# A change to a kernel

A Trainium2 kernel in Tile for eight cores. Each change is traced through the code before it is run; then its result is given, and at the end why.

## The inputs

From the reference program:

~~~python
kernel_name = 'mk_adj_ffn_d1_adj_r2_d6138a'
_drawn_inputs = setup_float32
def setup_float32(seed: int=0):
    np.random.seed(seed)
    _w = jnp.asarray
    def _rec_inputs():
        import jax
        import jax.numpy as jnp
        _gk = jax.random.key(0)
        x = -0.0005207 + 1.001 * jax.random.normal(jax.random.fold_in(_gk, 1), (4096, 128), jnp.float32)
        _w = (1.0 + jnp.arange(4096, dtype=jnp.float32)) ** (-0.5)
        _w = _w / _w.mean()
        _pij = jnp.clip(0.000976562 * _w[:, None] * _w[None, :], 0.0, 1.0)
        _a = jax.random.uniform(jax.random.fold_in(_gk, 2), (4096, 4096)) < _pij
        _a = jnp.logical_or(_a, jnp.swapaxes(_a, -1, -2))
        _a = jnp.logical_or(_a, jnp.eye(4096, dtype=bool))
        _af = _a.astype(jnp.float32)
        _af = _af * jax.random.uniform(jax.random.fold_in(_gk, 3), (4096, 4096), jnp.float32, 0.05, 2.05)
        adj = _af
        return (x, adj)
    x, adj = _rec_inputs()
    def _L0_gnn_setup():
        import jax, jax.numpy as jnp
        import numpy as np
        N = 4096
        D = 128
        CUTOFF = 1.0
        MU = 1.0
        SIGMA = 0.5
        def sensitivity(r, mu, sigma):
            return jnp.exp(-(1.0 / r - 1.0 / mu) ** 2 / (2.0 * sigma * sigma))
        key = jax.random.key(0)
        k_z, k_d, k_w = jax.random.split(key, 3)
        z = jax.random.normal(k_z, (N, D), dtype=jnp.float32)
        dist_matrix = jax.random.uniform(k_d, (N, N), dtype=jnp.float32) * 2.0 + 0.05
        W = jax.random.normal(k_w, (D, D), dtype=jnp.float32)
        B = jnp.zeros((D,), dtype=jnp.float32)
        return {'z': z, 'dist_matrix': dist_matrix, 'W': W, 'B': B}
    _L0_gnn_all = _L0_gnn_setup()
    _L0_gnn_in = {k: v for k, v in _L0_gnn_all.items() if k in ('W', 'B')}
    del _L0_gnn_all
    def _L0_ffn_setup():
        import jax, jax.numpy as jnp
        import numpy as np
        N_EXPERTS = 8
        TOP_K = 2
        key = jax.random.key(0)
        ks = jax.random.split(key, 5)
        B, T, C, E, H = (8, 1024, 128, 8, 341)
        scale = 1.0 / np.sqrt(C)
        return {'x': jax.random.normal(ks[0], (B, T, C), dtype=jnp.float32), 'router_w': jax.random.normal(ks[1], (E, C), dtype=jnp.float32) * scale, 'w1': jax.random.normal(ks[2], (E, H, C), dtype=jnp.float32) * scale, 'w2': jax.random.normal(ks[3], (E, C, H), dtype=jnp.float32) * (1.0 / np.sqrt(H)), 'w3': jax.random.normal(ks[4], (E, H, C), dtype=jnp.float32) * scale}
    _L0_ffn_all = _L0_ffn_setup()
    _L0_ffn_in = {k: v for k, v in _L0_ffn_all.items() if k in ('router_w', 'w1', 'w2', 'w3')}
    del _L0_ffn_all
    return {'x': x, 'adj': adj, 'L0_gnn_W': _L0_gnn_in['W'], 'L0_gnn_B': _L0_gnn_in['B'], 'L0_ffn_router_w': _L0_ffn_in['router_w'], 'L0_ffn_w1': _L0_ffn_in['w1'], 'L0_ffn_w2': _L0_ffn_in['w2'], 'L0_ffn_w3': _L0_ffn_in['w3']}
def setup_float32(seed=0):
    import zlib
    import numpy as np
    out = dict(_drawn_inputs(seed))
    spreads = {'L0_gnn_B': (0.0, 0.418)}
    factors = {}
    for name, (base, spread) in spreads.items():
        noise = np.random.default_rng([zlib.crc32(name.encode()), seed]).standard_normal(out[name].shape)
        drawn = base * np.exp(spread * noise) if base else spread * noise
        out[name] = jnp.asarray(drawn.astype(out[name].dtype))
    for name, factor in factors.items():
        out[name] = (out[name] * factor).astype(out[name].dtype)
    return out
def setup_inputs():
    return {k: jnp.asarray(v).astype(jnp.bfloat16) for k, v in setup_float32(0).items()}
~~~

## The kernel

This version passes the check below.

~~~python
import math
import concourse.bass as bass
from concourse import mybir
from concourse.masks import make_identity
A = mybir.ActivationFunctionType
O = mybir.AluOpType
X = mybir.AxisListType.X
BF = mybir.dt.bfloat16
F16 = mybir.dt.float16
F32 = mybir.dt.float32
I16 = mybir.dt.int16
EG = mybir.EngineType
PSUM = bass.MemoryType.PSUM
GROUPS = [list(range(8))]
E, H, C = 8, 341, 128
HC = (128, 128, 85)
WSLOT = 2 * H + 3 * C
B0 = 1.0 / 18.03125
A0 = 8.5 * B0
LO_BITS = float(0x3D80)
BIG = 64.0
RT2 = math.sqrt(2.0)
GC = math.sqrt(math.pi) / 2
UNITS = [
    (0, 0, 1024),
    (0, 1024, 1024),
    (0, 2048, 2048),
    (1, 0, 2048),
    (1, 2048, 2048),
    (2, 0, 2048),
    (2, 2048, 2048),
    (3, 0, 2048),
    (3, 2048, 1024),
    (3, 3072, 1024),
]
NU = len(UNITS)
def input_shard_spec():
    m = ("core_a", "core_b", "hbm")
    return {
        "adj": (m, None),
        "x": (m, None),
        "L0_ffn_w1": (m, None, None),
        "L0_ffn_w2": (m, None, None),
        "L0_ffn_w3": (m, None, None),
    }
def kernel(tc, ins, outs):
    nc = tc.nc
    x, adj = ins["x"], ins["adj"]
    out = outs[0]
    V, S, G, T = nc.vector, nc.scalar, nc.gpsimd, nc.tensor
    with (
        tc.sbuf_pool(name="const", bufs=1) as cp,
        tc.sbuf_pool(name="adj", bufs=5) as ap,
        tc.sbuf_pool(name="work", bufs=3) as wp,
        tc.sbuf_pool(name="small", bufs=2) as sp,
        tc.tile_pool(name="psum", bufs=1, space=PSUM) as pp,
    ):
        def bank(nm, tag="t"):
            return pp.tile([128, 512], F32, name=nm, tag=tag, bufs={"t": 5, "acc": 2, "misc": 1}[tag])
        man = tc.manual_schedule(engines={EG.PE, EG.Activation, EG.DVE, EG.Pool})
        man.__enter__()
        xt = cp.tile([128, 4, C], BF, name="xt")
        nc.sync.dma_start(out=xt[:], in_=x[:, :].rearrange("(b p) f -> p b f", p=128))
        adj4 = adj[:, :].rearrange("(p b) j -> b p j", b=4)
        rt = {}
        def load(u):
            b, c0, n = UNITS[u]
            rt[u] = ap.tile([128, n], BF, name=f"r{u}", tag="r")
            nc.sync.dma_start(out=rt[u][:], in_=adj4[b, :, c0 : c0 + n])
        load(0)
        wg = cp.tile([128, C], BF, name="wg")
        S.dma_start(out=wg[:], in_=ins["L0_gnn_W"][:, :])
        bg = cp.tile([128, C], BF, name="bg")
        S.dma_start(out=bg[:], in_=ins["L0_gnn_B"][:].unsqueeze(0).to_broadcast([128, C]))
        w1 = cp.tile([128, 3, C], BF, name="w1")
        w3 = cp.tile([128, 3, C], BF, name="w3")
        w2 = cp.tile([128, H], BF, name="w2")
        rw = cp.tile([8, C], BF, name="rw")
        for u in range(1, 4):
            load(u)
        for wt, nm in ((w1, "L0_ffn_w1"), (w3, "L0_ffn_w3")):
            nc.sync.dma_start(out=wt[:, 0:2, :], in_=ins[nm][0, 0:256, :].rearrange("(k p) c -> p k c", p=128))
            nc.sync.dma_start(out=wt[0:85, 2, :], in_=ins[nm][0, 256:341, :])
        nc.sync.dma_start(out=w2[:], in_=ins["L0_ffn_w2"][0, :, :])
        nc.sync.dma_start(out=rw[:], in_=ins["L0_ffn_router_w"][:, :])
        xr = cp.tile([128, 4, C], BF, name="xr")
        nc.sync.dma_start(out=xr[:], in_=x[:, :].rearrange("(p b) f -> p b f", b=4))
        for u in range(4, len(UNITS)):
            load(u)
        ident = cp.tile([128, 128], BF, name="ident")
        make_identity(nc, ident[:])
        identf = cp.tile([128, 128], F16, name="identf")
        G.tensor_copy(identf[:], ident[:])
        cen = cp.tile([128, 128], BF, name="cen")
        V.tensor_scalar(out=cen[:], in0=ident[:], scalar1=-1.0 / C, scalar2=None, op0=O.add)
        zeros = cp.tile([1, 512], BF, name="zeros")
        G.memset(zeros[:], 0.0)
        na0 = cp.tile([128, 1], F32, name="na0")
        G.memset(na0[:], -A0)
        mhalf = cp.tile([128, 4], F32, name="mhalf")
        G.memset(mhalf[:], -0.5)
        epst = cp.tile([128, 1], F32, name="epst")
        G.memset(epst[:], 1e-5)
        warm = cp.tile([128, 1], F32, name="warm")
        S.activation(warm[:], epst[:], A.Derivative_Erf)
        mine = cp.tile([128, 4, C], BF, name="mine")
        msg = cp.tile([128, 8, 4, C], BF, name="msg")
        wmine = cp.tile([128, WSLOT], BF, name="wmine")
        wall = cp.tile([128, 8, WSLOT], BF, name="wall")
        allo = cp.tile([128, 8, 4, C], BF, name="allo")
        G.memset(wmine[:, 2 * H + 2 * C :], 0.0)
        ccm = tc.collective(replica_groups=GROUPS, shared_outs=[msg[:], wall[:], allo[:]], sems=3)
        cc = ccm.__enter__()
        mv = cp.tile([128, 4, 2], F32, name="mv")
        for b in range(4):
            st = sp.tile([128, V.BN_STATS_DIM], F32, tag="st")
            V.bn_stats(out=st[:], in_=xt[:, b, :])
            V.bn_aggr(out=mv[:, b, :], in_=st[:])
        ve1 = cp.tile([128, 4], F32, name="ve1")
        G.tensor_scalar(out=ve1[:], in0=mv[:, :, 1], scalar1=1.0, scalar2=1e-5, op0=O.mult, op1=O.add)
        rs1 = cp.tile([128, 4], F32, name="rs1")
        G.tensor_tensor(out=rs1[:], in0=ve1[:], in1=mhalf[:], op=O.pow)
        wcp = bank("wcp", "misc")
        T.matmul(wcp[:, 0:C], cen[:], wg[:], start=True, stop=True)
        wc = cp.tile([128, C], BF, name="wc")
        S.copy(wc[:], wcp[:, 0:C])
        xp = bank("xp")
        xpb = xp[:].bitcast(BF)[:, 0:512]
        for b in range(4):
            T.transpose(xpb[:, b * 128 : (b + 1) * 128], xt[:, b, :], ident[:])
        xtT = cp.tile([128, 512], BF, name="xtT")
        S.copy(xtT[:], xpb)
        mp = bank("mp")
        for b in range(4):
            T.matmul(mp[:, b * C : (b + 1) * C], xtT[:, b * 128 : (b + 1) * 128], wc[:], start=True, stop=True)
        y0s, ts, gs, ms, y1s = {}, {}, {}, {}, {}
        def st_t(u):
            st_y0(u)
            st_t2(u)
        def st_y0(u):
            b, c0, n = UNITS[u]
            r = rt[u]
            y0s[u] = wp.tile([128, n], BF, name=f"y0_{u}", tag="y0")
            V.tensor_scalar(
                out=y0s[u][:].bitcast(I16), in0=r[:].bitcast(I16), scalar1=LO_BITS, scalar2=-1.0, op0=O.max, op1=O.mult
            )
        def st_t2(u):
            b, c0, n = UNITS[u]
            ts[u] = wp.tile([128, n], F16, name=f"t_{u}", tag="t")
            V.tensor_tensor(out=ts[u][:], in0=rt[u][:], in1=y0s[u][:], op=O.mult)
        def st_g(u):
            n = UNITS[u][2]
            h = n // 2
            gs[u] = wp.tile([128, n], F16, name=f"g_{u}", tag="g")
            y1s[u] = wp.tile([128, n], F16, name=f"y1_{u}", tag="y1", bufs=4)
            S.activation(gs[u][:, 0:h], ts[u][:, 0:h], A.Identity, bias=na0[:], scale=-B0)
            G.tensor_scalar(out=gs[u][:, h:n], in0=ts[u][:, h:n], scalar1=-B0, scalar2=-A0, op0=O.mult, op1=O.add)
            if n == 2048:
                G.tensor_tensor(out=y1s[u][:, h:n], in0=gs[u][:, h:n], in1=y0s[u][:, h:n], op=O.mult)
        def st_y(u):
            n = UNITS[u][2]
            h = n // 2 if n == 2048 else n
            V.tensor_tensor(out=y1s[u][:, 0:h], in0=gs[u][:, 0:h], in1=y0s[u][:, 0:h], op=O.mult)
        def st_m(u):
            n = UNITS[u][2]
            ms[u] = wp.tile([128, n], BF, name=f"m_{u}", tag="m", bufs=4)
            V.tensor_scalar(out=ms[u][:], in0=rt[u][:], scalar1=1.0, scalar2=BIG, op0=O.is_ge, op1=O.mult)
        wTs = {}
        def st_T(u, qs=None):
            b, c0, n = UNITS[u]
            for q in range(n // 512) if qs is None else qs:
                tp = bank(f"tp{u}_{q}")
                for j in range(4):
                    s = slice(q * 512 + j * 128, q * 512 + (j + 1) * 128)
                    d = tp[:, j * 128 : (j + 1) * 128]
                    T.matmul(d, y1s[u][:, s], identf[:], start=True, stop=False)
                    T.matmul(d, ms[u][:, s], ident[:], start=False, stop=True)
                wT = cp.tile([128, 512], BF, name=f"wT{u}_{q}")
                S.activation(wT[:], tp[:], A.Derivative_Erf, bias=-RT2, scale=RT2)
                wTs[b, c0 // 512 + q] = wT
        def st_main(u):
            b, c0, n = UNITS[u]
            for q in range(n // 512):
                main(b, c0 // 512 + q)
        accs = {}
        def main(b, k):
            if k == 0:
                accs[b] = bank(f"acc{b}", "acc")
            for j in range(4):
                T.matmul(
                    accs[b][:, 0:C], wTs[b, k][:, j * 128 : (j + 1) * 128], msg[:, k, j, :],
                    start=k == 0 and j == 0, stop=k == 7 and j == 3,
                )
        x2 = cp.tile([128, 4, C], F32, name="x2")
        xn = cp.tile([128, 4, C], BF, name="xn")
        xT = cp.tile([128, 4, 128], BF, name="xT")
        lg = cp.tile([128, 4, 8], F32, name="lg")
        rwT = cp.tile([128, 8], BF, name="rwT")
        mv2, rs2 = {}, {}
        def ln2a(b):
            V.scalar_tensor_tensor(
                out=x2[:, b, :], in0=accs[b][:, 0:C], scalar=GC, in1=xr[:, b, :], op0=O.mult, op1=O.add
            )
            st = sp.tile([128, V.BN_STATS_DIM], F32, tag="st")
            V.bn_stats(out=st[:], in_=x2[:, b, :])
            mv2[b] = cp.tile([128, 2], F32, name=f"mv2_{b}")
            V.bn_aggr(out=mv2[b][:], in_=st[:])
            ve = sp.tile([128, 1], F32, tag="ve")
            G.tensor_scalar(out=ve[:], in0=mv2[b][:, 1:2], scalar1=1.0, scalar2=1e-5, op0=O.mult, op1=O.add)
            rs2[b] = cp.tile([128, 1], F32, name=f"rs2_{b}")
            G.tensor_tensor(out=rs2[b][:], in0=ve[:], in1=mhalf[:, 0:1], op=O.pow)
        def ln2b(b):
            V.tensor_scalar(
                out=xn[:, b, :], in0=x2[:, b, :], scalar1=mv2[b][:, 0:1], scalar2=rs2[b][:], op0=O.subtract, op1=O.mult
            )
        tbs = {}
        def tr(b):
            tbs[b] = bank(f"xnT{b}", "misc")
            tbb = tbs[b][:].bitcast(BF)[:, 0:128]
            T.transpose(tbb, xn[:, b, :], ident[:])
            S.copy(xT[:, b, :], tbb)
        def lgt(b):
            T.matmul(tbs[b][:, 256:264], xT[:, b, :], rwT[:], start=True, stop=True)
            V.tensor_copy(lg[:, b, :], tbs[b][:, 256:264])
        gates = cp.tile([128, 4, 8], BF, name="gates")
        def gate(b0, nb):
            sh = [128, nb, 8]
            bs = slice(b0, b0 + nb)
            top = sp.tile(sh, F32, tag="top")
            for b in range(nb):
                V.max(out=top[:, b, :], in_=lg[:, b0 + b, :])
            d = sp.tile(sh, F32, tag="d")
            V.tensor_tensor(out=d[:], in0=lg[:, bs, :], in1=top[:, :, 0:1].to_broadcast(sh), op=O.subtract)
            mk = sp.tile(sh, F32, tag="mk")
            V.tensor_tensor(out=mk[:], in0=lg[:, bs, :], in1=top[:, :, 1:2].to_broadcast(sh), op=O.is_ge)
            th = sp.tile(sh, F32, tag="th")
            S.activation(th[:], d[:], A.Tanh, scale=0.5)
            yield
            den = sp.tile(sh, F32, tag="den")
            V.tensor_scalar(out=den[:], in0=th[:], scalar1=-1.0, scalar2=1.0, op0=O.mult, op1=O.add)
            rec = sp.tile(sh, F32, tag="rec")
            V.reciprocal(rec[:], den[:])
            ex = sp.tile(sh, F32, tag="ex")
            V.scalar_tensor_tensor(out=ex[:], in0=th[:], scalar=1.0, in1=rec[:], op0=O.add, op1=O.mult)
            ge = sp.tile(sh, F32, tag="ge")
            V.tensor_tensor(out=ge[:], in0=ex[:], in1=mk[:], op=O.mult)
            zs = sp.tile([128, nb], F32, tag="zs")
            V.tensor_reduce(out=zs[:], in_=ex[:], axis=X, op=O.add)
            ss = sp.tile([128, nb], F32, tag="ss")
            V.tensor_reduce(out=ss[:], in_=ge[:], axis=X, op=O.add)
            dn = sp.tile([128, nb], F32, tag="dn")
            V.scalar_tensor_tensor(out=dn[:], in0=zs[:], scalar=1e-9, in1=ss[:], op0=O.mult, op1=O.add)
            rd = sp.tile([128, nb], F32, tag="rd")
            V.reciprocal(rd[:], dn[:])
            V.tensor_tensor(out=gates[:, bs, :], in0=ge[:], in1=rd[:].unsqueeze(2).to_broadcast(sh), op=O.mult)
        fin = cp.tile([128, 4, C], BF, name="fin")
        NA = 384
        xA = xT[:, 0:3, :].rearrange("p b f -> p (b f)")
        GA, XG, SL = {}, {}, {}
        def a_gate(e):
            gp = bank(f"gp{e}", "misc")
            for b in range(3):
                T.matmul(
                    gp[:, b * 128 : (b + 1) * 128], gates[:, b, e : e + 1].to_broadcast([128, 128]), ident[:],
                    start=True, stop=True,
                )
            XG[e] = wp.tile([128, NA], BF, name=f"xg{e}", tag="xg")
            V.tensor_tensor(out=XG[e][:], in0=gp[:, 0:NA], in1=xA, op=O.mult)
        def a_h1(i):
            e, k = divmod(i, 3)
            n, o = HC[k], k * 128
            h1 = bank(f"h1_{i}")
            T.matmul(h1[0:n, 0:NA], wall[:, e, o : o + n], xA, start=True, stop=True)
            s = wp.tile([128, NA], BF, name=f"s_{i}", tag="s", bufs=5)
            S.activation(s[0:n, :], h1[0:n, 0:NA], A.Silu)
            SL[i] = s
        HH = {}
        def a_h3(i):
            e, k = divmod(i, 3)
            n, o = HC[k], H + k * 128
            h3 = bank(f"h3_{i}")
            T.matmul(h3[0:n, 0:NA], wall[:, e, o : o + n], XG[e][:], start=True, stop=True)
            h = wp.tile([128, NA], BF, name=f"h_{i}", tag="h")
            V.tensor_tensor(out=h[0:n, :], in0=h3[0:n, 0:NA], in1=SL[i][0:n, :], op=O.mult)
            HH[i] = h
        def w2s(e, k):
            return wall[0 : HC[k], e, 2 * H + k * C : 2 * H + (k + 1) * C]
        def a_w2(i, y):
            e, k = divmod(i, 3)
            n = HC[k]
            for b in range(3):
                T.matmul(
                    y[:, b * C : (b + 1) * C], HH[i][0:n, b * 128 : (b + 1) * 128], w2s(e, k),
                    start=False, stop=i == 23, skip_group_check=True,
                )
        GB = {}
        def b_gate(q):
            gp = bank(f"gpb{q}", "misc")
            for e in range(4):
                T.matmul(
                    gp[:, e * 128 : (e + 1) * 128], gates[:, 3, q * 4 + e : q * 4 + e + 1].to_broadcast([128, 128]),
                    ident[:], start=True, stop=True,
                )
            GB[q] = cp.tile([128, 4, 128], BF, name=f"xgb{q}")
            V.tensor_tensor(
                out=GB[q][:], in0=gp[:].rearrange("p (e t) -> p e t", e=4),
                in1=xT[:, 3:4, :].to_broadcast([128, 4, 128]), op=O.mult,
            )
        def b_h1(i):
            q, k = divmod(i, 3)
            n, o = HC[k], k * 128
            h1 = bank(f"bh1_{i}")
            for e in range(4):
                T.matmul(h1[0:n, e * 128 : (e + 1) * 128], wall[:, q * 4 + e, o : o + n], xT[:, 3, :], start=True, stop=True)
            s = wp.tile([128, 512], BF, name=f"bs_{i}", tag="bs", bufs=6)
            S.activation(s[0:n, :], h1[0:n, :], A.Silu)
            SL["b", i] = s
        def b_h3(i):
            q, k = divmod(i, 3)
            n, o = HC[k], H + k * 128
            h3 = bank(f"bh3_{i}")
            for e in range(4):
                T.matmul(
                    h3[0:n, e * 128 : (e + 1) * 128], wall[:, q * 4 + e, o : o + n], GB[q][:, e, :], start=True, stop=True
                )
            h = wp.tile([128, 512], BF, name=f"bh_{i}", tag="bh")
            V.tensor_tensor(out=h[0:n, :], in0=h3[0:n, :], in1=SL["b", i][0:n, :], op=O.mult)
            HH["b", i] = h
        def b_w2(i, y):
            q, k = divmod(i, 3)
            n = HC[k]
            for e in range(4):
                T.matmul(
                    y[:, 0:C], HH["b", i][0:n, e * 128 : (e + 1) * 128], w2s(q * 4 + e, k),
                    start=i == 0 and e == 0, stop=i == 5 and e == 3,
                )
        def weights():
            for wt, o in ((w1, 0), (w3, H)):
                tp = bank("wtp")
                tpb = tp[:].bitcast(BF)
                for k, n in enumerate(HC):
                    T.transpose(tpb[:, k * 128 : k * 128 + n], wt[0:n, k, :], ident[0:n, 0:n])
                S.copy(wmine[:, o : o + H], tpb[:, 0:H])
            tp = bank("wtp2")
            tpb = tp[:].bitcast(BF)[:, 0:384].rearrange("p (k c) -> p k c", k=3)
            for k, n in enumerate(HC):
                T.transpose(tpb[0:n, k, :], w2[:, k * 128 : k * 128 + n], ident[:])
            w2o = wmine[:, 2 * H :].rearrange("p (k c) -> p k c", k=3)
            S.copy(w2o[:, 0:2, :], tpb[:, 0:2, :])
            S.copy(w2o[0:85, 2, :], tpb[0:85, 2, :])
            rp = bank("rp", "misc")
            rpb = rp[:].bitcast(BF)[:, 0:8]
            T.transpose(rpb, rw[:], ident[0:8, 0:8])
            S.copy(rwT[:], rpb)
        def bcast(dst, src, sem):
            inc = cc.remote_dma_broadcast_einops(dst, src, remote_sem=sem, repeat="R p f -> S p R f")
            cc.wait_inc(sem, inc, acquire=[dst])
        st_t(0)
        st_g(0)
        st_t(1)
        st_g(1)
        st_m(0)
        st_m(1)
        for b in range(4):
            V.scalar_tensor_tensor(
                out=mine[:, b, :], in0=mp[:, b * C : (b + 1) * C], scalar=rs1[:, b : b + 1], in1=bg[:],
                op0=O.mult, op1=O.add,
            )
        bcast(msg[:].rearrange("p r b f -> p r (b f)"), mine[:].rearrange("p b f -> p (b f)"), cc.sems[0])
        st_y(0)
        st_T(0)
        for u in range(2, NU):
            st_y0(u)
            st_y(u - 1)
            st_t2(u)
            st_g(u)
            st_m(u)
            st_T(u - 1)
            if u == 2:
                weights()
            if u == 3:
                bcast(wall[:], wmine[:], cc.sems[1])
            for v in {5: (0, 1), 6: (2,), 7: (3,), 8: (4,), 9: (5, 6)}.get(u, ()):
                st_main(v)
            if u == 7:
                ln2a(0)
            if u == 8:
                ln2b(0)
            if u == 9:
                tr(0)
                ln2a(1)
        st_y(NU - 1)
        ln2a(2)
        lgt(0)
        st_T(NU - 1)
        ln2b(1)
        tr(1)
        st_main(7)
        st_main(8)
        ln2b(2)
        lgt(1)
        tr(2)
        lgt(2)
        gA = gate(0, 3)
        next(gA)
        for i in range(3):
            a_h1(i)
        st_main(9)
        ln2a(3)
        list(gA)
        man.__exit__(None, None, None)
        yA = bank("yA", "acc")
        T.matmul(yA[:, 0:NA], zeros[:, 0:128], zeros[:, 0:NA], start=True, stop=False, skip_group_check=True)
        a_gate(0)
        ln2b(3)
        tr(3)
        lgt(3)
        for i in range(24):
            if i % 3 == 0 and i // 3 + 1 < 8:
                a_gate(i // 3 + 1)
            if i == 6:
                list(gate(3, 1))
            if i in (15, 18):
                b_gate((i - 15) // 3)
            a_h3(i)
            if i + 3 < 24:
                a_h1(i + 3)
            else:
                b_h1(i + 3 - 24)
            if i >= 1:
                a_w2(i - 1, yA)
        a_w2(23, yA)
        V.tensor_tensor(
            out=fin[:, 0:3, :], in0=yA[:, 0:NA].rearrange("p (b f) -> p b f", b=3), in1=x2[:, 0:3, :], op=O.add
        )
        yB = bank("yB", "acc")
        for i in range(6):
            b_h3(i)
            if i + 3 < 6:
                b_h1(i + 3)
            if i >= 1:
                b_w2(i - 1, yB)
        b_w2(5, yB)
        V.tensor_tensor(out=fin[:, 3, :], in0=yB[:, 0:C], in1=x2[:, 3, :], op=O.add)
        bcast(allo[:].rearrange("p r b f -> p r (b f)"), fin[:].rearrange("p b f -> p (b f)"), cc.sems[2])
        ccm.__exit__(None, None, None)
        outv = out[:, :].rearrange("(c p b) f -> c p b f", p=128, b=4)
        for c in range(8):
            eng = nc.sync if c % 2 else nc.scalar
            eng.dma_start(out=outv[c], in_=allo[:, c, :, :])
~~~

## The check

Each version is built for the chip and then run in the instruction-level simulator with its race detector on. The run must end, and the outputs must be finite and agree with the reference within bounds. A version can fail by a data race, a semaphore race, a deadlock, NaN or inf, wrong values, a read of memory that it has not written, or a refusal by the build. The simulator fills memory that was never written with NaN and refuses most reads of bytes that still belong to an earlier tile. Tile gives a tile its slot at its first write; tiles of one tag take their slots in the order in which the code first writes them, while other ready work may be reordered; a deadlock over slots is found when the kernel is built.

## Change 1, to the kernel above

~~~diff
--- before.py
+++ after.py
@@ -99,6 +99,8 @@
         G.memset(na0[:], -A0)
         mhalf = cp.tile([128, 4], F32, name="mhalf")
         G.memset(mhalf[:], -0.5)
+        half = cp.tile([128, 2, 8], F32, name="half")
+        G.memset(half[:], 0.5)
         epst = cp.tile([128, 1], F32, name="epst")
         G.memset(epst[:], 1e-5)
         warm = cp.tile([128, 1], F32, name="warm")
@@ -223,117 +225,104 @@
             T.matmul(tbs[b][:, 256:264], xT[:, b, :], rwT[:], start=True, stop=True)
             V.tensor_copy(lg[:, b, :], tbs[b][:, 256:264])
         gates = cp.tile([128, 4, 8], BF, name="gates")
-        def gate(b0, nb):
-            sh = [128, nb, 8]
-            bs = slice(b0, b0 + nb)
-            top = sp.tile(sh, F32, tag="top")
-            for b in range(nb):
-                V.max(out=top[:, b, :], in_=lg[:, b0 + b, :])
-            d = sp.tile(sh, F32, tag="d")
-            V.tensor_tensor(out=d[:], in0=lg[:, bs, :], in1=top[:, :, 0:1].to_broadcast(sh), op=O.subtract)
-            mk = sp.tile(sh, F32, tag="mk")
+        sh = [128, 2, 8]
+        def gate(g, by_erf):
+            bs = slice(2 * g, 2 * g + 2)
+            def t(nm, shape=sh):
+                return cp.tile(shape, F32, name=f"{nm}_{g}")
+            top, d, mk, ex, ge = t("top"), t("d"), t("mk"), t("ex"), t("ge")
+            zs, ss, dn, rd = (t(nm, [128, 2]) for nm in ("zs", "ss", "dn", "rd"))
+            for b in range(2):
+                V.max(out=top[:, b, :], in_=lg[:, 2 * g + b, :])
+            hi = top[:, :, 0:1].to_broadcast(sh)
+            if by_erf:
+                V.tensor_tensor(out=d[:], in0=hi, in1=lg[:, bs, :], op=O.subtract)
+                z = t("z")
+                G.tensor_tensor(out=z[:], in0=d[:], in1=half[:], op=O.pow)
+            else:
+                V.tensor_tensor(out=d[:], in0=lg[:, bs, :], in1=hi, op=O.subtract)
+                th = t("th")
+                S.activation(th[:], d[:], A.Tanh, scale=0.5)
             V.tensor_tensor(out=mk[:], in0=lg[:, bs, :], in1=top[:, :, 1:2].to_broadcast(sh), op=O.is_ge)
-            th = sp.tile(sh, F32, tag="th")
-            S.activation(th[:], d[:], A.Tanh, scale=0.5)
             yield
-            den = sp.tile(sh, F32, tag="den")
-            V.tensor_scalar(out=den[:], in0=th[:], scalar1=-1.0, scalar2=1.0, op0=O.mult, op1=O.add)
-            rec = sp.tile(sh, F32, tag="rec")
-            V.reciprocal(rec[:], den[:])
-            ex = sp.tile(sh, F32, tag="ex")
-            V.scalar_tensor_tensor(out=ex[:], in0=th[:], scalar=1.0, in1=rec[:], op0=O.add, op1=O.mult)
-            ge = sp.tile(sh, F32, tag="ge")
+            if by_erf:
+                S.activation(ex[:], z[:], A.Derivative_Erf)
+            else:
+                den, rec = t("den"), t("rec")
+                V.tensor_scalar(out=den[:], in0=th[:], scalar1=-1.0, scalar2=1.0, op0=O.mult, op1=O.add)
+                V.reciprocal(rec[:], den[:])
+                yield
+                V.scalar_tensor_tensor(out=ex[:], in0=th[:], scalar=1.0, in1=rec[:], op0=O.add, op1=O.mult)
+            yield
             V.tensor_tensor(out=ge[:], in0=ex[:], in1=mk[:], op=O.mult)
-            zs = sp.tile([128, nb], F32, tag="zs")
             V.tensor_reduce(out=zs[:], in_=ex[:], axis=X, op=O.add)
-            ss = sp.tile([128, nb], F32, tag="ss")
+            yield
             V.tensor_reduce(out=ss[:], in_=ge[:], axis=X, op=O.add)
-            dn = sp.tile([128, nb], F32, tag="dn")
+            yield
             V.scalar_tensor_tensor(out=dn[:], in0=zs[:], scalar=1e-9, in1=ss[:], op0=O.mult, op1=O.add)
-            rd = sp.tile([128, nb], F32, tag="rd")
             V.reciprocal(rd[:], dn[:])
+            yield
             V.tensor_tensor(out=gates[:, bs, :], in0=ge[:], in1=rd[:].unsqueeze(2).to_broadcast(sh), op=O.mult)
         fin = cp.tile([128, 4, C], BF, name="fin")
-        NA = 384
-        xA = xT[:, 0:3, :].rearrange("p b f -> p (b f)")
-        GA, XG, SL = {}, {}, {}
-        def a_gate(e):
-            gp = bank(f"gp{e}", "misc")
-            for b in range(3):
+        XG, SL, HH, Y = {}, {}, {}, {}
+        def xtg(g):
+            return xT[:, 2 * g : 2 * g + 2, :].rearrange("p b f -> p (b f)")
+        def m_gate(g, q):
+            gp = bank(f"gp{g}_{q}", "misc")
+            for e in range(2):
+                for b in range(2):
+                    o = (e * 2 + b) * 128
+                    T.matmul(
+                        gp[:, o : o + 128],
+                        gates[:, 2 * g + b, 2 * q + e : 2 * q + e + 1].to_broadcast([128, 128]),
+                        ident[:], start=True, stop=True,
+                    )
+            XG[g, q] = wp.tile([128, 2, 256], BF, name=f"xg{g}_{q}", tag="xg")
+            V.tensor_tensor(
+                out=XG[g, q][:], in0=gp[:].rearrange("p (e t) -> p e t", e=2),
+                in1=xtg(g).unsqueeze(1).to_broadcast([128, 2, 256]), op=O.mult,
+            )
+        def m_h1(g, i):
+            q, k = divmod(i, 3)
+            n, o = HC[k], k * 128
+            h1 = bank(f"h1_{g}_{i}")
+            for e in range(2):
                 T.matmul(
-                    gp[:, b * 128 : (b + 1) * 128], gates[:, b, e : e + 1].to_broadcast([128, 128]), ident[:],
+                    h1[0:n, e * 256 : (e + 1) * 256], wall[:, 2 * q + e, o : o + n], xtg(g), start=True, stop=True
+                )
+            s = wp.tile([128, 512], BF, name=f"s_{g}_{i}", tag="s", bufs=5)
+            S.activation(s[0:n, :], h1[0:n, :], A.Silu)
+            SL[g, i] = s
+        def m_h3(g, i):
+            q, k = divmod(i, 3)
+            n, o = HC[k], H + k * 128
+            h3 = bank(f"h3_{g}_{i}")
+            for e in range(2):
+                T.matmul(
+                    h3[0:n, e * 256 : (e + 1) * 256], wall[:, 2 * q + e, o : o + n], XG[g, q][:, e, :],
                     start=True, stop=True,
                 )
-            XG[e] = wp.tile([128, NA], BF, name=f"xg{e}", tag="xg")
-            V.tensor_tensor(out=XG[e][:], in0=gp[:, 0:NA], in1=xA, op=O.mult)
-        def a_h1(i):
-            e, k = divmod(i, 3)
-            n, o = HC[k], k * 128
-            h1 = bank(f"h1_{i}")
-            T.matmul(h1[0:n, 0:NA], wall[:, e, o : o + n], xA, start=True, stop=True)
-            s = wp.tile([128, NA], BF, name=f"s_{i}", tag="s", bufs=5)
-            S.activation(s[0:n, :], h1[0:n, 0:NA], A.Silu)
-            SL[i] = s
-        HH = {}
-        def a_h3(i):
-            e, k = divmod(i, 3)
-            n, o = HC[k], H + k * 128
-            h3 = bank(f"h3_{i}")
-            T.matmul(h3[0:n, 0:NA], wall[:, e, o : o + n], XG[e][:], start=True, stop=True)
-            h = wp.tile([128, NA], BF, name=f"h_{i}", tag="h")
-            V.tensor_tensor(out=h[0:n, :], in0=h3[0:n, 0:NA], in1=SL[i][0:n, :], op=O.mult)
-            HH[i] = h
-        def w2s(e, k):
-            return wall[0 : HC[k], e, 2 * H + k * C : 2 * H + (k + 1) * C]
-        def a_w2(i, y):
-            e, k = divmod(i, 3)
-            n = HC[k]
-            for b in range(3):
-                T.matmul(
-                    y[:, b * C : (b + 1) * C], HH[i][0:n, b * 128 : (b + 1) * 128], w2s(e, k),
-                    start=False, stop=i == 23, skip_group_check=True,
-                )
-        GB = {}
-        def b_gate(q):
-            gp = bank(f"gpb{q}", "misc")
-            for e in range(4):
-                T.matmul(
-                    gp[:, e * 128 : (e + 1) * 128], gates[:, 3, q * 4 + e : q * 4 + e + 1].to_broadcast([128, 128]),
-                    ident[:], start=True, stop=True,
-                )
-            GB[q] = cp.tile([128, 4, 128], BF, name=f"xgb{q}")
-            V.tensor_tensor(
-                out=GB[q][:], in0=gp[:].rearrange("p (e t) -> p e t", e=4),
-                in1=xT[:, 3:4, :].to_broadcast([128, 4, 128]), op=O.mult,
-            )
-        def b_h1(i):
-            q, k = divmod(i, 3)
-            n, o = HC[k], k * 128
-            h1 = bank(f"bh1_{i}")
-            for e in range(4):
-                T.matmul(h1[0:n, e * 128 : (e + 1) * 128], wall[:, q * 4 + e, o : o + n], xT[:, 3, :], start=True, stop=True)
-            s = wp.tile([128, 512], BF, name=f"bs_{i}", tag="bs", bufs=6)
-            S.activation(s[0:n, :], h1[0:n, :], A.Silu)
-            SL["b", i] = s
-        def b_h3(i):
-            q, k = divmod(i, 3)
-            n, o = HC[k], H + k * 128
-            h3 = bank(f"bh3_{i}")
-            for e in range(4):
-                T.matmul(
-                    h3[0:n, e * 128 : (e + 1) * 128], wall[:, q * 4 + e, o : o + n], GB[q][:, e, :], start=True, stop=True
-                )
-            h = wp.tile([128, 512], BF, name=f"bh_{i}", tag="bh")
-            V.tensor_tensor(out=h[0:n, :], in0=h3[0:n, :], in1=SL["b", i][0:n, :], op=O.mult)
-            HH["b", i] = h
-        def b_w2(i, y):
+            h = wp.tile([128, 512], BF, name=f"h_{g}_{i}", tag="h")
+            V.tensor_tensor(out=h[0:n, :], in0=h3[0:n, :], in1=SL[g, i][0:n, :], op=O.mult)
+            HH[g, i] = h
+        def m_w2(g, i):
             q, k = divmod(i, 3)
             n = HC[k]
-            for e in range(4):
-                T.matmul(
-                    y[:, 0:C], HH["b", i][0:n, e * 128 : (e + 1) * 128], w2s(q * 4 + e, k),
-                    start=i == 0 and e == 0, stop=i == 5 and e == 3,
-                )
+            if i == 0:
+                Y[g] = bank(f"y{g}", "acc")
+                T.matmul(Y[g][:, 0:256], zeros[:, 0:128], zeros[:, 0:256], start=True, stop=False, skip_group_check=True)
+            for e in range(2):
+                for b in range(2):
+                    T.matmul(
+                        Y[g][:, b * C : (b + 1) * C], HH[g, i][0:n, e * 256 + b * 128 : e * 256 + (b + 1) * 128],
+                        wall[0:n, 2 * q + e, 2 * H + k * C : 2 * H + (k + 1) * C],
+                        start=False, stop=i == 11 and e == 1, skip_group_check=True,
+                    )
+        def m_out(g):
+            bs = slice(2 * g, 2 * g + 2)
+            V.tensor_tensor(
+                out=fin[:, bs, :], in0=Y[g][:, 0:256].rearrange("p (b f) -> p b f", b=2), in1=x2[:, bs, :], op=O.add
+            )
         def weights():
             for wt, o in ((w1, 0), (w3, H)):
                 tp = bank("wtp")
@@ -360,15 +349,16 @@
         st_t(1)
         st_g(1)
         st_m(0)
-        st_m(1)
+        st_y(0)
         for b in range(4):
             V.scalar_tensor_tensor(
                 out=mine[:, b, :], in0=mp[:, b * C : (b + 1) * C], scalar=rs1[:, b : b + 1], in1=bg[:],
                 op0=O.mult, op1=O.add,
             )
         bcast(msg[:].rearrange("p r b f -> p r (b f)"), mine[:].rearrange("p b f -> p (b f)"), cc.sems[0])
-        st_y(0)
+        st_m(1)
         st_T(0)
+        gA = gate(0, True)
         for u in range(2, NU):
             st_y0(u)
             st_y(u - 1)
@@ -380,68 +370,67 @@
                 weights()
             if u == 3:
                 bcast(wall[:], wmine[:], cc.sems[1])
-            for v in {5: (0, 1), 6: (2,), 7: (3,), 8: (4,), 9: (5, 6)}.get(u, ()):
+            for v in {3: (0, 1)}.get(u, (u - 2,) if u > 3 else ()):
                 st_main(v)
+            if u == 6:
+                ln2a(0)
             if u == 7:
-                ln2a(0)
+                ln2b(0)
+                tr(0)
             if u == 8:
-                ln2b(0)
+                lgt(0)
+                ln2a(1)
             if u == 9:
-                tr(0)
-                ln2a(1)
+                ln2b(1)
+                tr(1)
+                lgt(1)
         st_y(NU - 1)
+        next(gA)
         ln2a(2)
-        lgt(0)
         st_T(NU - 1)
-        ln2b(1)
-        tr(1)
-        st_main(7)
+        next(gA)
         st_main(8)
+        next(gA)
+        next(gA)
         ln2b(2)
-        lgt(1)
+        next(gA)
         tr(2)
+        for _ in gA:
+            pass
+        st_main(9)
         lgt(2)
-        gA = gate(0, 3)
-        next(gA)
+        m_gate(0, 0)
         for i in range(3):
-            a_h1(i)
-        st_main(9)
+            m_h1(0, i)
         ln2a(3)
-        list(gA)
+        gB = gate(1, False)
+        for g in range(2):
+            for i in range(12):
+                m_h3(g, i)
+                if i + 3 < 12:
+                    m_h1(g, i + 3)
+                elif g == 0:
+                    m_h1(1, i + 3 - 12)
+                if g == 0 and i == 2:
+                    ln2b(3)
+                    tr(3)
+                    lgt(3)
+                if g == 0 and i >= 4:
+                    next(gB, None)
+                if i % 3 == 1 and i < 9:
+                    m_gate(g, i // 3 + 1)
+                if i >= 1:
+                    m_w2(g, i - 1)
+                elif g == 1:
+                    m_w2(0, 11)
+                    m_out(0)
+            if g == 0:
+                for _ in gB:
+                    pass
+                m_gate(1, 0)
+        m_w2(1, 11)
+        m_out(1)
         man.__exit__(None, None, None)
-        yA = bank("yA", "acc")
-        T.matmul(yA[:, 0:NA], zeros[:, 0:128], zeros[:, 0:NA], start=True, stop=False, skip_group_check=True)
-        a_gate(0)
-        ln2b(3)
-        tr(3)
-        lgt(3)
-        for i in range(24):
-            if i % 3 == 0 and i // 3 + 1 < 8:
-                a_gate(i // 3 + 1)
-            if i == 6:
-                list(gate(3, 1))
-            if i in (15, 18):
-                b_gate((i - 15) // 3)
-            a_h3(i)
-            if i + 3 < 24:
-                a_h1(i + 3)
-            else:
-                b_h1(i + 3 - 24)
-            if i >= 1:
-                a_w2(i - 1, yA)
-        a_w2(23, yA)
-        V.tensor_tensor(
-            out=fin[:, 0:3, :], in0=yA[:, 0:NA].rearrange("p (b f) -> p b f", b=3), in1=x2[:, 0:3, :], op=O.add
-        )
-        yB = bank("yB", "acc")
-        for i in range(6):
-            b_h3(i)
-            if i + 3 < 6:
-                b_h1(i + 3)
-            if i >= 1:
-                b_w2(i - 1, yB)
-        b_w2(5, yB)
-        V.tensor_tensor(out=fin[:, 3, :], in0=yB[:, 0:C], in1=x2[:, 3, :], op=O.add)
         bcast(allo[:].rearrange("p r b f -> p r (b f)"), fin[:].rearrange("p b f -> p (b f)"), cc.sems[2])
         ccm.__exit__(None, None, None)
         outv = out[:, :].rearrange("(c p b) f -> c p b f", p=128, b=4)
~~~

### Trace

1. Hunks in order.
 - `half` [128,2,8] F32, memset 0.5 on Pool.
 - `gate(g, by_erf)` becomes a five- or six-yield generator over two row blocks. Its tiles move from `sp` tags to `cp` tiles named `{nm}_{g}`. Group 0 uses `pow` plus `Derivative_Erf`; group 1 keeps Tanh.
 - The a_/b_ helpers (3 blocks + 1 block) become m_ helpers (2 + 2 blocks, two experts per 512-column bank). They touch tags `xg`, `s`, `h`, banks `t`, `misc`, `acc`.
 - `st_y(0)` moves ahead of `mine`; `st_m(1)` moves after the msg broadcast.
 - `st_main(u-2)` runs earlier; `ln2a`, `ln2b`, `tr`, `lgt` shift.
 - The whole tail is rewritten, and `man.__exit__` moves past the FFN.

2. `half`: written by `G.memset(half[:], 0.5)` long before `G.tensor_tensor(out=z[:], in0=d[:], in1=half[:], op=O.pow)`. All three operands are SBUF F32 [128,2,8], so Pool touches no PSUM. Is `d` ever negative? `hi` is `top[:, :, 0:1]`, the row maximum, and `d = hi - lg`, so d >= 0 and equals +0 at the maximum; 0 to the 0.5 is 0. No NaN from a root.

3. Does the erf route give the right gate? Derivative_Erf(z) = (2/sqrt(pi)) exp(-z²) = k·exp(-d). `ge = ex*mk`, `ss = sum ge`, `zs = sum ex`, and the gate is `ge/(1e-9*zs + ss)`: k cancels. In group 1, (1+th)/(1-th) with th = tanh(x/2) is exp(x), as before. `mk` still compares with `top[:, :, 1:2]`. Values hold.

4. Generator counts. gA stops: after `mk`; after `ex`; after `zs`; after `ss`; after `rd`; then `gates` and end. The tail calls `next(gA)` five times, then `for _ in gA`, so no StopIteration escapes. gB has one more stop (after `rec`): six yields. It is called with default None for i = 4..11, eight times, then drained. `gates[:,2:4]` is therefore written before `m_gate(1, 0)`.

5. Are gate inputs written? gA's first step reads `lg[:,0]` and `lg[:,1]`; `lgt(0)` ran at u=8 and `lgt(1)` at u=9. gB's first step, at i=4, reads lg 2 and 3; `lgt(2)` precedes `m_gate(0, 0)` and `lgt(3)` is at i=2. Names such as `top_0` and `top_1` are distinct in a bufs=1 pool. If tags came from a shared variable instead, the passing `wT` tiles (same variable, different `name=`, many alive at once) could not be served by one slot; the name separates them.

6. Early hunk. DVE now runs st_t(0), st_t(1), st_m(0), st_y(0), mine, st_m(1). `st_y(0)` reads `gs[0]`, written by ACT and Pool in `st_g(0)`, earlier in code; neither waits on anything after st_y(0). `ms[1]` is read first by `st_T(1)` at u=2, after `st_m(1)`. Tag `m` order stays m_0, m_1, m_2; y1 order stays y1_0, y1_1 (u=2, before st_g(2) writes y1_2). Closed.

7. Does `st_main` find its weights? u=3: units 0 and 1, with `st_T(0)` before the loop and `st_T(1)` at u=2. u=6: unit 4, st_T(4) at u=5. u=9: unit 7, st_T(7) at u=8. Tail: st_main(8) after st_T(8) at u=9; st_main(9) after `st_T(NU - 1)`. Each `wTs[b, k]` key exists.
 PE now stalls for msg already at u=3. Can that stall close a cycle? `mine`, its broadcast and, at u=2, `weights()` are all earlier in PE/ACT/DVE order, and `bcast(wall...)` is written before that st_main. Nothing another core must send for msg sits behind the stall. The lowering of `wait_inc` is not printed, but the dependence runs forward on any engine.

8. `acc`, two slots: acc0 (u=3), acc1 (unit 3, u=5), acc2 (unit 5, u=7), acc3 (unit 7, u=9), y0, y1. acc2 needs acc0's last read, `ln2a(0)` at u=6; acc0 finished with unit 2 at u=4. acc3 needs `ln2a(1)` at u=8; acc1 finished at u=6. y0 (g=0, i=1) needs `ln2a(2)` in the tail; y1 (g=1, i=1) needs `ln2a(3)`, before the loop. All releases are earlier in code.

9. `misc`, one slot: wcp, rp, xnT0 (u=7, freed by lgt(0) at u=8), xnT1 (u=9, freed by lgt(1)), xnT2, gp0_0, gp0_1 (i=1), xnT3 (i=2), gp0_2 (i=4), gp0_3, gp1_0 and on. Is any owner overtaken? xnT2 is held from tr(2) to lgt(2), with only `st_main(9)` on PE between, in an acc bank. gp0_0 follows lgt(2). Each gp bank is freed by the XG multiply written in the same `m_gate`. No interleaving.

10. Tail cross-waits under manual order. PE: st_T(9), main(8), tr(2), main(9), lgt(2). DVE: gate step 1, ln2a(2), ge/zs, ss, ln2b(2), dn/rd, gates, lg copy. ACT: st_T(9) evacuation, `ex`, xT copy. tr(2) waits for ln2b(2), which follows `ge`, which waits for `ex`, which waits for z on Pool and the ACT evacuation of st_T(9), whose matmuls precede. z waits for `d`, earlier on DVE. No back edge.

11. FFN loop. First trip i=0: h3_0_0, h1_0_3. i=1: h3, h1_0_4, m_gate(0,1), m_w2(0,0). Tag `t` order h1_0, h1_1, h1_2, h3_0, h1_3, h3_1: the sixth reuses h1_0's slot, read by Silu 0, already issued. h1_5 reuses h3_0's slot, read by DVE h(0). `s` bufs 5: s(i+3) reuses s(i-2), read by m_h3(i-2). `h` bufs 3: h(i) reuses h(i-3), read by m_w2(i-3) at i-2.
 `xg` bufs 3: XG(0,3) at i=7 reuses XG(0,0), last read at i=2; XG(1,0) reuses XG(0,1), last read at i=5. XG q is made at i=1,4,7 and used from i=3,6,9.

12. Last and boundary trips. g=0, i=9..11 issue m_h1(1,0..2), reading `xtg(1)` = xT 2 and 3; xT 3 is copied by tr(3) at i=2. At g=1, i=0, `m_w2(0, 11)` then `m_out(0)`. After i=11, m_w2(1,11) and m_out(1). Each of 12 indices per group is consumed once; 4 pairs × 3 chunks covers 24 expert chunks.

13. Accumulation. The zero matmul with start=True over 256 columns precedes start=False matmuls. The Trainium skill's PSUM page says a first_mm clears the bits of the bank and sets those it writes, so later ones add onto 0. No second start reaches that bank. The h1, h3 and gp banks carry several start=True matmuls, but on disjoint columns and each complete in itself, so clearing bits loses nothing.

14. Indices. gp columns `(e*2+b)*128` viewed as (e, t) with t=256 match `xtg(g).unsqueeze(1)` repeated over e. HH slice `e*256 + b*128` matches h1's `e*256` halves. Weight rows use `0:n` with n=85 for k=2, so unwritten rows of `s` and `h` are not read. Each output is 512 F32 or fewer, one bank. VectorE reads one PSUM input per instruction, as that page requires.

15. Space: `bs` (6 KiB), `bh` (3 KiB) and two `xgb` leave; `xg`, `s`, `h` grow by 256 B per buffer, 11 buffers. Net shrinks. `fin` is fully written by the two m_out calls before the final broadcast.

16. No fault stands. The riskiest new access is the msg read by main at u=3, with PE in fixed order; it closes because `bcast(msg...)` and `bcast(wall...)` both precede that `st_main` and depend only on earlier work. Next is the single `misc` bank, closed by `lgt(2)` standing before `m_gate(0, 0)`. Forecast: passes.

Verdict before the run: it passes the check (chance of passing: 88 in 100).

### Result

The version passed the check.

## Why change 1 passed

A near version deadlocked:

~~~text
concourse.bass_interp.DeadlockException: Deadlock detected!
Tile gp0_0_911 (needed by I-912, InstMatmult from kernel.py::275) is waiting for a slot of tag 'misc' of pool 'psum' (bufs=1); all of that tag's slots are held by xnT2_899.
If the tiles on a line above must be live at the same time, raise bufs= for their tag or give some of them another tag.
Core 0, ins I-913, InstMatmult from kernel.py::275 deadlocked waiting for instruction I-912, InstMatmult from kernel.py::275 to start in instruction I-913
Core 0, ins I-914, InstMatmult from kernel.py::275 deadlocked waiting for instruction I-913, InstMatmult from kernel.py::275 to start in instruction I-914
[cut]
~~~

From that version to this one:

~~~diff
--- before.py
+++ after.py
@@ -399,6 +399,6 @@
             pass
         st_main(9)
+        lgt(2)
         m_gate(0, 0)
-        lgt(2)
         for i in range(3):
             m_h1(0, i)
@@ -415,5 +415,4 @@
                     ln2b(3)
                     tr(3)
-                if g == 0 and i == 3:
                     lgt(3)
                 if g == 0 and i >= 4:
~~~

The easiest place to break is the one-slot PSUM tag `misc` (`bufs={"t": 5, "acc": 2, "misc": 1}`), which the `xnT` and `gp` banks share in turn. `tr(2)` puts xnT2 in that slot. The bank is not finished there: `lgt(2)` writes `tbs[b][:, 256:264]` into it and its `V.tensor_copy` reads it out. Only that copy ends xnT2's use.

`m_gate(0, 0)` then needs the slot for gp0_0. In this version `lgt(2)` is written before `m_gate(0, 0)`, so PE issues the logit matmul first, the copy frees the bank, and gp0_0 can start.

The near version had the two calls the other way round. Its message says gp0_0_911, needed by I-912, waits for a slot of `misc` held by xnT2_899. PE is in `tc.manual_schedule(engines={EG.PE, ...})`, so the matmul of `lgt(2)` likely stood behind the waiting I-912; the uncut lines show I-913 and I-914 queued behind it in the same way, but do not name that matmul.

The rule comes from the code and the message: on an engine kept in written order, the last use of a single-slot tile must precede the first write of the tag's next tile. Later owners keep to it: `tr(3)` and `lgt(3)` stand together at i=2, between `m_gate(0, 1)` at i=1 and `m_gate(0, 2)` at i=4.

On a chip. No chip run of this version is shown, and a pass in the simulator leaves that open.

The trace in hindsight. The forecast was right. Step 9 decided it: xnT2 is held from `tr(2)` to `lgt(2)`, only `st_main(9)` lies between on PE, and gp0_0 follows. Step 16 put the msg read first and `misc` second; the near version's run shows the second to be the live risk. Recounted: five and six yields, `t` slot reuse at h3_1 and h1_5, 11 buffers growing by 256 B. Step 5 inferred from the `wT` tiles that `name=` gives separate slots, and step 7 left the lowering of `wait_inc` open. The pass bears out the first; for the second, `wait_inc` only declares the count, and later accesses of the acquired buffer wait, so no engine is held at the call.

To carry over. When a rewrite reorders calls that share a one-slot PSUM tag under a manual schedule, list the tag's owners in written order and check that each owner's last use, here the logit matmul and copy after the transpose, stands before the next owner's first write.
